# Two transformer layers with latent attention, top-1 experts and cosine mixing

A Trainium2 kernel in raw Bass, and a series of changes to it. Each change is traced through the code, then its result is given.

The kernel runs one transformer block on each of B = 4 sequences in a first loop, stores the results in `between`, and in a second loop applies a cosine-similarity mixing step followed by the same block. Each block normalises `x`, forms queries directly and keys and values through a latent projection, runs causal attention on scores built from three-part BF16 splits, and adds a top-1 expert network of 16 hidden chunks. The sync block moves data, the Pool block computes powers and splits, the scalar block copies banks, takes exponentials and applies half of the ReLUs, the tensor block multiplies and transposes, and the vector block does the remaining arithmetic. SBUF buffers are fixed, and the PSUM pairs `SC`, `W` and `A` alternate. Ordering between the blocks is by semaphores that are never reset: `Signal.at` turns the part, the loop index and a step number into a running threshold, on top of a starting count of 1 that the sync block gives every `Signal`.

## The inputs

The reference program's inputs, by name, type and shape:

~~~text
L0_attn_x: float32 [4, 512, 128]
L0_ffn_norm1_w: float32 [128]
L0_ffn_norm2_w: float32 [128]
L0_ffn_Wq: float32 [128, 128]
L0_ffn_Wdkv: float32 [64, 128]
L0_ffn_Wuk: float32 [128, 64]
L0_ffn_Wuv: float32 [128, 64]
L0_ffn_Wo: float32 [128, 128]
L0_ffn_ln_g: float32 [64]
L0_ffn_ln_b: float32 [64]
L0_ffn_gate_w: float32 [4, 128]
L0_ffn_gate_b: float32 [4]
L0_ffn_W1: float32 [4, 512, 128]
L0_ffn_b1: float32 [4, 512]
L0_ffn_W2: float32 [4, 128, 512]
L0_ffn_b2: float32 [4, 128]
~~~

## The kernel

This version passes the check below.

~~~python
from contextlib import ExitStack
import numpy as np
import concourse.bass as bass
from concourse import mybir
F32 = mybir.dt.float32
BF16 = mybir.dt.bfloat16
ALU = mybir.AluOpType
ACT = mybir.ActivationFunctionType
AX = mybir.AxisListType
P = 128
B, T, D = 4, 512, 128
NT = T // P
NH, HD = 16, 8
NPAIR = NH // 2
NG = NH // 4
LAT = 64
NE, HID = 4, 512
NC = HID // P
NCH = NE * NC
SLOT_Q = (0, 0, 0, 1, 1, 2)
SLOT_K = (0, 1, 2, 0, 1, 0)
MAXROW = 8 * len(SLOT_Q)
PCOLS = 1280
KT_AT = {0: (0, 0), 1: (512, 128), 3: (896, 384), 2: (1024, 256)}
MASKED = -1e30
SCALE = float(1.0 / np.sqrt(HD))
LN_EPS, RMS_EPS, COS_EPS = 1e-5, 1e-6, 1e-8
RECIP_CAP = 1e18
class Signal:
    def __init__(self, sem, ffn, mid=0):
        self.sem, self.ffn, self.mid = sem, ffn, mid
    def at(self, part, n):
        kind, layer, b = part
        if layer == 0:
            return b * self.ffn + n + 1
        base = B * self.ffn + n + 1 + (self.mid if kind == "ffn" else 0)
        return b * (self.ffn + self.mid) + base
DVE_FFN, DVE_MID = 18, 9
def program(nc, x_in, out, w):
    ctx = ExitStack()
    with ctx:
        def sb(name, shape, dt=F32):
            return ctx.enter_context(nc.sbuf_tensor(name, shape, dt))
        def sem(name):
            return ctx.enter_context(nc.semaphore(name))
        signals = []
        def signal(name, ffn, mid=0):
            signals.append(Signal(sem(name), ffn, mid))
            return signals[-1]
        between = nc.dram_tensor("between", [B, T, D], F32, kind="Internal").ap()
        q_parts_d = nc.dram_tensor("q_parts_d", [3, P, T], BF16, kind="Internal").ap()
        k_parts_d = nc.dram_tensor("k_parts_d", [3, P, T], BF16, kind="Internal").ap()
        nmax_d = nc.dram_tensor("nmax_d", [3 * NH, T], BF16, kind="Internal").ap()
        wq = sb("wq", [P, 2, P])
        wdkv = sb("wdkv", [P, LAT])
        wukv_raw = sb("wukv_raw", [LAT, 2 * P])
        lat_affine = sb("lat_affine", [LAT, P])
        wk = sb("wk", [P, 2, P])
        wv = sb("wv", [P, P])
        wo = sb("wo", [P, P])
        gate = sb("gate", [P, NE])
        gate_b = sb("gate_b", [P, NE])
        w1 = sb("w1", [P, NE * HID])
        w2 = sb("w2", [P, NCH, D])
        b1 = sb("b1", [P, NCH])
        b2 = sb("b2", [NE, D])
        relu_b1 = sb("relu_b1", [P, NCH])
        relu_b1_by_e = sb("relu_b1_by_e", [P, NCH, NE])
        idle_sum = sb("idle_sum", [P, 1])
        own_bias = sb("own_bias", [NE, D])
        n1w = sb("n1w", [P, 1])
        n2w = sb("n2w", [P, 1])
        lng = sb("lng", [LAT, 1])
        lnb = sb("lnb", [LAT, 1])
        cos = sb("cos", [P, T])
        sin = sb("sin", [P, T])
        ident = sb("ident", [P, P])
        ident_b = sb("ident_b", [P, P], BF16)
        mask_q = sb("mask_q", [P, P], BF16)
        mask_k = sb("mask_k", [P, P], BF16)
        sel_e = sb("sel_e", [NE, NE, P], BF16)
        rank = sb("rank", [P, NT, NE])
        half_pow = sb("half_pow", [P, 8])
        x = sb("x", [P, NT, D])
        u = sb("u", [P, NT, D + 1])
        n = sb("n", [P, NT, D])
        stats = sb("stats", [P, NT, 6])
        mv = sb("mv", [P, NT, 2])
        met = sb("met", [P, 1])
        zero = sb("zero", [P, 1])
        powin = sb("powin", [P, 8])
        powout = sb("powout", [P, 8])
        nT = sb("nT", [P, T])
        zn = sb("zn", [P, NT, P])
        znT = sb("znT", [P, T])
        rope_a = sb("rope_a", [P, 2, T])
        rope_b = sb("rope_b", [P, 2, T])
        qk = sb("qk", [P, 2, T])
        rest = sb("rest", [P, 2, T])
        parts = sb("parts", [P, 2, 3, T], BF16)
        qs = sb("qs", [P, NPAIR, T], BF16)
        kz = sb("kz", [P, NH, T], BF16)
        v = sb("v", [P, NT, NH, 32])
        nmax = sb("nmax", [P, NT, NH])
        nmax_rest = sb("nmax_rest", [P, NT, NH])
        nmax_parts = sb("nmax_parts", [P, NT, P], BF16)
        nmaxT = sb("nmaxT", [3 * NH, T], BF16)
        pT = sb("pT", [P, 2, 4, PCOLS])
        oT_raw = sb("oT_raw", [P, NG, T])
        recip = sb("recip", [P, NT, 4])
        o = sb("o", [P, NT, D])
        oT = sb("oT", [P, T])
        x2 = sb("x2", [P, NT, D])
        square = sb("square", [P, D])
        n2 = sb("n2", [P, NT, D])
        n2T = sb("n2T", [P, T])
        base = sb("base", [P, NT, D])
        logit = sb("logit", [P, NT, NE])
        top = sb("top", [P, NT])
        onehot = sb("onehot", [P, NT, NE])
        ohT = sb("ohT", [NE, T])
        ohT_b = sb("ohT_b", [NE, T], BF16)
        xe = sb("xe", [P, NE, T])
        hid = sb("hid", [P, 4, T])
        yT = sb("yT", [P, T])
        res = sb("res", [P, NT, D])
        rnorm = sb("rnorm", [P, NT])
        rnorm_w = sb("rnorm_w", [P, NT, P])
        rrow = sb("rrow", [P, T])
        sim = xe
        esim = hid
        SC = [ctx.enter_context(nc.psum_tensor(f"score{i}", [P, 2, 512], F32)) for i in range(2)]
        W = [ctx.enter_context(nc.psum_tensor(f"work{i}", [P, 512], F32)) for i in range(2)]
        A = [ctx.enter_context(nc.psum_tensor(f"accum{i}", [P, 512], F32)) for i in range(2)]
        loads = sem("loads")
        ones_loaded = sem("ones_loaded")
        setup_pe = sem("setup_pe")
        setup_dve = sem("setup_dve")
        setup_pool = sem("setup_pool")
        x_loaded = signal("x_loaded", 16, 0)
        pow_in = signal("pow_in", 3, 2)
        pow_out = signal("pow_out", 3, 2)
        dve_step = signal("dve_step", 0)
        pool_step = signal("pool_step", 6)
        n_ready = signal("n_ready", 1)
        u_ready = signal("u_ready", 1, 1)
        qk_ready = signal("qk_ready", 2)
        parts_ready = signal("parts_ready", 2)
        parts_stored = signal("parts_stored", 32)
        stacks_loaded = signal("stacks_loaded", 16 * 26)
        nmax_ready = signal("nmax_ready", 1)
        nmax_stored = signal("nmax_stored", 16)
        nmax_loaded = signal("nmax_loaded", 32)
        sc_full = [signal(f"sc_full{i}", 28) for i in range(2)]
        sc_free = [signal(f"sc_free{i}", 28) for i in range(2)]
        w_full = [signal(f"w_full{i}", 19, 3) for i in range(2)]
        w_free = [signal(f"w_free{i}", 19, 3) for i in range(2)]
        a_full = [signal(f"a_full{i}", 3 - i, 1) for i in range(2)]
        a_free = [signal(f"a_free{i}", 2, 1) for i in range(2)]
        n2_ready = signal("n2_ready", 1)
        onehot_ready = signal("onehot_ready", 1)
        y_step = signal("y_step", NCH)
        yT_ready = signal("yT_ready", 1)
        res_ready = signal("res_ready", 1)
        out_stored = signal("out_stored", 16)
        rnorm_ready = signal("rnorm_ready", 0, 1)
        mid_loaded = sem("mid_loaded")
        setup_steps = sem("setup_steps")
        exp_ready = signal("exp_ready", 0, 4)
        x_new = signal("x_new", 0, 1)
        dve_step.ffn, dve_step.mid = DVE_FFN, DVE_MID
        block = ctx.enter_context(nc.Block())
        (T_N, LATENT, Q, QR, T_Z, K, KR, V, T_NMAX) = range(9)
        T_OUT = 9
        T_O, WO, T_N2, LOGIT, T_OH = range(13, 18)
        MASK = 18
        HIDDEN = 22
        N_STEP = HIDDEN + NCH
        (T_U, RROW, DOTS) = range(3)
        def full(eng, part, k):
            eng.wait_ge(w_full[k % 2].sem, w_full[k % 2].at(part, k // 2 + 1))
        def free(eng, part, k):
            eng.wait_ge(w_free[k % 2].sem, w_free[k % 2].at(part, k // 2 + 1))
        @block.sync
        def _(sp):
            for s in signals:
                sp.sem_inc(s.sem, 1)
            for dst, src in ((wq[:, 0, :], w["WqT"]), (wdkv[:, :], w["WdkvT"]), (wukv_raw[:, 0:P], w["WukT"]),
                             (wukv_raw[:, P:], w["WuvT"]), (wo[:, :], w["WoT"]), (gate[:, :], w["gateT"]),
                             (gate_b[:, :], w["gate_b"].to_broadcast([P, NE])), (b1[:, :], w["b1T"]),
                             (b2[:, :], w["b2"]), (n1w[:, :], w["n1"]), (n2w[:, :], w["n2"]), (lng[:, :], w["ln_g"]),
                             (lnb[:, :], w["ln_b"]), (cos[:, :], w["cos"]), (sin[:, :], w["sin"]),
                             (w1[:, :], w["W1T"]), (w2[:, :, :], w["W2T"])):
                sp.dma_start(dst, src).then_inc(loads, 16)
            sp.wait_ge(setup_pool, 1)
            for j in range(2):
                rows = kz[:, :, :].rearrange("r (p j) n -> r j p n", j=2)[64 * j + MAXROW:64 * j + MAXROW + 3, j]
                sp.dma_start(rows, w["ones"]).then_inc(ones_loaded, 16)
            def ffn(part):
                _, layer, b = part
                if layer == 0:
                    sp.wait_ge(res_ready.sem, res_ready.at(part, 0))
                    sp.dma_start(x[:, :, :], x_in[b].rearrange("(t p) d -> p t d", p=P)).then_inc(x_loaded.sem, 16)
                for s, (dst, q) in enumerate(((q_parts_d, 0), (k_parts_d, 1))):
                    sp.wait_ge(parts_ready.sem, parts_ready.at(part, s + 1))
                    sp.dma_start(dst.rearrange("s p n -> p s n"), parts[:, q]).then_inc(parts_stored.sem, 16)
                for i in range(2):
                    sp.wait_ge(sc_full[i].sem, sc_full[i].at(part, 0))
                sp.wait_ge(parts_stored.sem, parts_stored.at(part, 32))
                for j in range(2):
                    r = 64 * j
                    qd = q_parts_d.rearrange("s (p j d) n -> s j d p n", j=2, d=HD)
                    kd = k_parts_d.rearrange("s (p j d) n -> s j d p n", j=2, d=HD)
                    kzj = kz[:, :, :].rearrange("r (p j) n -> r j p n", j=2)
                    for s in range(6):
                        sp.dma_start(qs[r + 8 * s:r + 8 * s + 8, :, :], qd[SLOT_Q[s], j]).then_inc(stacks_loaded.sem, 16)
                    sp.dma_start(qs[r + MAXROW:r + MAXROW + 3, :, :], w["zeros"]).then_inc(stacks_loaded.sem, 16)
                for j in range(2):
                    r = 64 * j
                    for s in range(6):
                        sp.dma_start(kzj[r + 8 * s:r + 8 * s + 8, j], kd[SLOT_K[s], j]).then_inc(stacks_loaded.sem, 16)
                free(sp, part, T_NMAX)
                sp.dma_start(nmax_d, nmaxT[:, :]).then_inc(nmax_stored.sem, 16)
                sp.wait_ge(nmax_stored.sem, nmax_stored.at(part, 16))
                for j in range(2):
                    r = 64 * j + MAXROW
                    sp.dma_start(qs[r:r + 3, :, :], nmax_d.rearrange("(s p j) n -> j s p n", s=3, j=2)[j])\
                      .then_inc(nmax_loaded.sem, 16)
                sp.wait_ge(res_ready.sem, res_ready.at(part, 1))
                dst = between if layer == 0 else out
                sp.dma_start(dst[b].rearrange("(t p) d -> p t d", p=P), res[:, :, :]).then_inc(out_stored.sem, 16)
            with sp.Fori(0, B) as b:
                ffn(("ffn", 0, b))
            sp.wait_ge(out_stored.sem, 16 * B + 1)
            with sp.Fori(0, B) as b:
                part = ("mid", 1, b)
                sp.wait_ge(res_ready.sem, res_ready.at(part, 0))
                sp.dma_start(x[:, :, :], between[b].rearrange("(t p) d -> p t d", p=P)).then_inc(mid_loaded, 16)
                ffn(("ffn", 1, b))
            sp.wait_ge(out_stored.sem, 2 * 16 * B + 1)
        @block.gpsimd
        def _(pool):
            pool.memset(half_pow[:, :], -0.5)
            pool.memset(zero[:, :], 0.0)
            pool.memset(nmax_parts[:, :, :], 0.0)
            pool.memset(ident[:, :], 0.0)
            pool.memset(ident_b[:, :], 0.0)
            pool.memset(mask_q[:, :], 0.0)
            pool.memset(mask_k[:, :], 0.0)
            pool.memset(sel_e[:, :, :], 0.0)
            pool.memset(lat_affine[:, :], 0.0)
            pool.memset(zn[:, :, :], 0.0)
            pool.memset(kz[:, :, :], 0.0)
            pool.memset(qs[:, :, :], 0.0)
            pool.memset(v[:, :, :, :], 0.0)
            for e in range(NE):
                pool.memset(rank[:, :, e:e + 1], float(NE - e))
            pool.memset(relu_b1_by_e[:, :, :], 0.0)
            pool.memset(u[:, :, D:D + 1], 1.0).then_inc(setup_pool, 1)
            pool.wait_ge(setup_pool, 1)
            pool.memset(zn[:, :, LAT:LAT + 1], 1.0)
            pool.memset(v[:, :, :, HD:HD + 1], 1.0)
            for m in (ident, ident_b):
                pool.affine_select(out=m[:, :], in_=m[:, :], compare_op=ALU.not_equal, fill=1.0, base=0,
                                   pattern=[[-1, P]], channel_multiplier=1)
            pool.affine_select(out=mask_q[:, :], in_=mask_q[:, :], compare_op=ALU.is_ge, fill=MASKED, base=0,
                               pattern=[[-1, P]], channel_multiplier=1)
            pool.affine_select(out=mask_k[:, :], in_=mask_k[:, :], compare_op=ALU.is_ge, fill=MASKED, base=0,
                               pattern=[[1, P]], channel_multiplier=-1)
            last = pool.affine_select(out=sel_e[:, :, :], in_=sel_e[:, :, :], compare_op=ALU.not_equal, fill=1.0, base=0,
                               pattern=[[-1, NE], [0, P]], channel_multiplier=1)
            last.then_inc(setup_pool, 1)
            def power(part, k, cols):
                pool.wait_ge(pow_in.sem, pow_in.at(part, k + 1))
                pool.tensor_tensor(powout[:, 0:cols], powin[:, 0:cols], half_pow[:, 0:cols], ALU.pow)\
                    .then_inc(pow_out.sem, 1)
            def split(part, s):
                zeros = zero[:, 0:1].to_broadcast([P, T])
                pool.wait_ge(parts_stored.sem, parts_stored.at(part, 0))
                pool.wait_ge(qk_ready.sem, qk_ready.at(part, s + 1))
                pool.tensor_tensor(parts[:, s, 0, :], qk[:, s, :], zeros, ALU.add).then_inc(pool_step.sem, 1)
                pool.wait_ge(pool_step.sem, pool_step.at(part, 3 * s + 1))
                pool.tensor_tensor(rest[:, s, :], qk[:, s, :], parts[:, s, 0, :], ALU.subtract).then_inc(pool_step.sem, 1)
                pool.wait_ge(pool_step.sem, pool_step.at(part, 3 * s + 2))
                pool.tensor_tensor(parts[:, s, 1, :], rest[:, s, :], zeros, ALU.add).then_inc(pool_step.sem, 1)
                pool.wait_ge(pool_step.sem, pool_step.at(part, 3 * s + 3))
                pool.tensor_tensor(parts[:, s, 2, :], rest[:, s, :], parts[:, s, 1, :], ALU.subtract)\
                    .then_inc(parts_ready.sem, 1)
            def ffn(part):
                power(part, 0, 8)
                power(part, 1, 4)
                split(part, 0)
                split(part, 1)
                power(part, 2, 4)
            with pool.Fori(0, B) as b:
                ffn(("ffn", 0, b))
            with pool.Fori(0, B) as b:
                mid = ("mid", 1, b)
                power(mid, 0, 4)
                power(mid, 1, 4)
                ffn(("ffn", 1, b))
        @block.scalar
        def _(act):
            def copy_work(part, k, dst, src):
                full(act, part, k)
                nc.scalar.activation(dst, src, ACT.Copy).then_inc(w_free[k % 2].sem, 1)
            def ffn(part):
                copy_work(part, T_N, nT[:, :], W[T_N % 2][:, :])
                copy_work(part, T_Z, znT[:, :], W[T_Z % 2][:, :])
                full(act, part, V)
                nc.scalar.activation(v[:, :, :, 0:HD],
                                     W[V % 2][:, :].rearrange("p (t h d) -> p t h d", t=NT, d=HD), ACT.Copy)\
                    .then_inc(w_free[V % 2].sem, 1)
                full(act, part, T_NMAX)
                nc.scalar.activation(nmaxT[:, :], W[T_NMAX % 2][0:3 * NH, :].bitcast(BF16)[:, 0:T], ACT.Copy)\
                    .then_inc(w_free[T_NMAX % 2].sem, 1)
                for p in range(NPAIR):
                    g, half = p // 2, 2 * (p % 2)
                    if p % 2 == 0:
                        act.wait_ge(a_full[g % 2].sem, a_full[g % 2].at(part, g // 2))
                    for z in range(3):
                        unit = 3 * p + z
                        sc = unit % 2
                        act.wait_ge(sc_full[sc].sem, sc_full[sc].at(part, 16 + unit // 2 + 1))
                        if z < 2:
                            ins = nc.scalar.activation(pT[:, g % 2, half + z, 0:1024],
                                                       SC[sc][:, :, :].rearrange("p a n -> p (a n)"), ACT.Exp, scale=SCALE)
                        else:
                            ins = nc.scalar.activation(pT[:, g % 2, half:half + 2, 1024:PCOLS],
                                                       SC[sc][:, 0, :].rearrange("p (j n) -> p j n", j=2),
                                                       ACT.Exp, scale=SCALE)
                        ins.then_inc(sc_free[sc].sem, 1)
                copy_work(part, T_O, oT[:, :], W[T_O % 2][:, :])
                copy_work(part, T_N2, n2T[:, :], W[T_N2 % 2][:, :])
                full(act, part, T_OH)
                nc.scalar.activation(ohT[:, :], W[T_OH % 2][0:NE, :], ACT.Copy)
                nc.scalar.activation(ohT_b[:, :], W[T_OH % 2][0:NE, :], ACT.Copy).then_inc(w_free[T_OH % 2].sem, 1)
                for c in range(0, NCH, 2):
                    full(act, part, HIDDEN + c)
                    if c >= 4:
                        act.wait_ge(y_step.sem, y_step.at(part, c - 3))
                    nc.scalar.activation(hid[:, c % 4, :], W[(HIDDEN + c) % 2][:, :], ACT.Relu, bias=b1[:, c:c + 1])\
                        .then_inc(w_free[(HIDDEN + c) % 2].sem, 1)
            act.wait_ge(loads, 16 * 17)
            with act.Fori(0, B) as b:
                ffn(("ffn", 0, b))
            with act.Fori(0, B) as b:
                mid = ("mid", 1, b)
                copy_work(mid, T_U, nT[:, :], W[T_U % 2][:, :])
                copy_work(mid, RROW, rrow[:, :], W[RROW % 2][:, :])
                for t in range(NT):
                    free(act, mid, DOTS + t)
                    nc.scalar.activation(esim[:, t, :], sim[:, t, :], ACT.Exp).then_inc(exp_ready.sem, 1)
                ffn(("ffn", 1, b))
        @block.tensor
        def _(pe):
            pe.wait_ge(setup_dve, 1)
            pe.matmul(W[0][:, 0:2 * P], lat_affine[:, :], wukv_raw[:, :], start=True, stop=True).then_inc(setup_pe, 1)
            for c in range(NCH):
                pe.matmul(W[1][:, 0:1], w2[:, c, :], relu_b1[:, c:c + 1], start=(c == 0), stop=(c == NCH - 1))
            for c in range(NCH):
                last = pe.matmul(A[0][0:NE, 0:D], relu_b1_by_e[:, c, :], w2[:, c, :],
                                 start=(c == 0), stop=(c == NCH - 1))
            last.then_inc(setup_pe, 1)
            pe.wait_ge(setup_dve, 2)
            def step(part, k, emit):
                f = w_free[k % 2]
                pe.wait_ge(f.sem, f.at(part, k // 2))
                emit(W[k % 2]).then_inc(w_full[k % 2].sem, 1)
            def transposes(src):
                def emit(bank):
                    for t in range(NT):
                        last = pe.transpose(bank[:, t * P:(t + 1) * P], src(t), ident[:, :])
                    return last
                return emit
            def product(lhsT, rhs, cols):
                return lambda bank: pe.matmul(bank[:, 0:cols], lhsT, rhs, start=True, stop=True)
            def by_token(src, weight, cols):
                def emit(bank):
                    for t in range(NT):
                        last = pe.matmul(bank[:, t * cols:(t + 1) * cols], src[:, t * P:(t + 1) * P], weight,
                                         start=True, stop=True)
                    return last
                return emit
            def max_unit(part, unit):
                p, qt = unit // NT, unit % NT
                sc, cols = unit % 2, (qt + 1) * P
                pe.wait_ge(sc_free[sc].sem, sc_free[sc].at(part, unit // 2))
                for j in range(2):
                    pe.matmul(SC[sc][:, j, 0:cols], qs[:, p, qt * P:(qt + 1) * P], kz[:, 2 * p + j, 0:cols],
                              start=True, stop=False)
                    last = pe.matmul(SC[sc][:, j, cols - P:cols], ident_b[:, :], mask_q[:, :], start=False, stop=True)
                last.then_inc(sc_full[sc].sem, 1)
            def key_tile(bank, at, p, h, kt):
                q0 = kt * P
                pe.matmul(bank[:, at:at + T - q0], kz[:, h, q0:q0 + P], qs[:, p, q0:T], start=True, stop=False)
                return pe.matmul(bank[:, at:at + P], ident_b[:, :], mask_k[:, :], start=False, stop=True)
            def score_unit(part, unit):
                p, z = unit // 3, unit % 3
                sc = unit % 2
                pe.wait_ge(sc_free[sc].sem, sc_free[sc].at(part, 16 + unit // 2))
                if z < 2:
                    h = 2 * p + z
                    key_tile(SC[sc][:, 0], 0, p, h, 0)
                    key_tile(SC[sc][:, 1], 0, p, h, 1)
                    last = key_tile(SC[sc][:, 1], 384, p, h, 3)
                else:
                    key_tile(SC[sc][:, 0], 0, p, 2 * p, 2)
                    last = key_tile(SC[sc][:, 0], 256, p, 2 * p + 1, 2)
                last.then_inc(sc_full[sc].sem, 1)
            def weighted_sum(part, g):
                a = g % 2
                for sc in range(2):
                    units = [q for q in range(6 * g, 6 * g + 6) if q % 2 == sc]
                    pe.wait_ge(sc_free[sc].sem, sc_free[sc].at(part, 16 + units[-1] // 2 + 1))
                pe.wait_ge(a_free[a].sem, a_free[a].at(part, g // 2))
                if g < 2:
                    last_read = (res_ready, yT_ready)[g]
                    pe.wait_ge(last_read.sem, last_read.at(part, 0))
                for i, (kt, (at, q0)) in enumerate(KT_AT.items()):
                    for j in range(4):
                        last = pe.matmul(A[a][32 * j:32 * j + 32, q0:T], v[:, kt, 4 * g + j, :],
                                         pT[:, a, j, at:at + T - q0], start=(i == 0), stop=(i == NT - 1))
                last.then_inc(a_full[a].sem, 1)
            def turn_out(part, g):
                pe.wait_ge(a_free[g % 2].sem, a_free[g % 2].at(part, g // 2 + 1))
                step(part, T_OUT + g, transposes(lambda t: oT_raw[:, g, t * P:(t + 1) * P]))
            def ffn(part):
                pe.wait_ge(n_ready.sem, n_ready.at(part, 1))
                step(part, T_N, transposes(lambda t: n[:, t, :]))
                free(pe, part, T_N)
                step(part, LATENT, by_token(nT, wdkv[:, :], LAT))
                step(part, Q, product(wq[:, 0, :], nT[:, :], T))
                free(pe, part, LATENT)
                step(part, QR, product(wq[:, 1, :], nT[:, :], T))
                step(part, T_Z, transposes(lambda t: zn[:, t, :]))
                free(pe, part, T_Z)
                step(part, K, product(wk[:, 0, :], znT[:, :], T))
                step(part, KR, product(wk[:, 1, :], znT[:, :], T))
                step(part, V, by_token(znT, wv[:, :], P))
                pe.wait_ge(stacks_loaded.sem, stacks_loaded.at(part, stacks_loaded.ffn))
                for unit in range(NPAIR * NT):
                    max_unit(part, unit)
                pe.wait_ge(nmax_ready.sem, nmax_ready.at(part, 1))
                def turn_max(bank):
                    for t in range(NT):
                        last = pe.transpose(bank[:, :].bitcast(BF16)[:, t * P:(t + 1) * P], nmax_parts[:, t, :],
                                            ident_b[:, :])
                    return last
                step(part, T_NMAX, turn_max)
                free(pe, part, V)
                pe.wait_ge(nmax_loaded.sem, nmax_loaded.at(part, 32))
                for unit in range(3 * NPAIR):
                    score_unit(part, unit)
                    if unit >= 7 and (unit - 7) % 6 == 0:
                        weighted_sum(part, (unit - 7) // 6)
                    if unit >= 10 and (unit - 10) % 6 == 0:
                        turn_out(part, (unit - 10) // 6)
                weighted_sum(part, NG - 1)
                turn_out(part, NG - 1)
                for g in (NG - 2, NG - 1):
                    free(pe, part, T_OUT + g)
                step(part, T_O, transposes(lambda t: o[:, t, :]))
                free(pe, part, T_O)
                step(part, WO, by_token(oT, wo[:, :], D))
                pe.wait_ge(n2_ready.sem, n2_ready.at(part, 1))
                step(part, T_N2, transposes(lambda t: n2[:, t, :]))
                free(pe, part, T_N2)
                step(part, LOGIT, by_token(n2T, gate[:, :], NE))
                pe.wait_ge(onehot_ready.sem, onehot_ready.at(part, 1))
                def turn_onehot(bank):
                    for t in range(NT):
                        last = pe.transpose(bank[0:NE, t * P:(t + 1) * P], onehot[:, t, :], ident[:, :])
                    return last
                step(part, T_OH, turn_onehot)
                free(pe, part, T_OH)
                for e in range(NE):
                    step(part, MASK + e, product(sel_e[:, e, :], ohT_b[:, :], T))
                pe.wait_ge(a_free[1].sem, a_free[1].at(part, 2))
                pe.matmul(A[1][:, :], own_bias[:, :], ohT[:, :], start=True, stop=False)
                def second(c):
                    free(pe, part, HIDDEN + c)
                    last = pe.matmul(A[1][:, :], w2[:, c, :], hid[:, c % 4, :], start=False, stop=(c == NCH - 1))
                    last.then_inc(y_step.sem, 1)
                for c in range(NCH):
                    if c % NC == 0:
                        free(pe, part, MASK + c // NC)
                    step(part, HIDDEN + c, product(w1[:, c * P:(c + 1) * P], xe[:, c // NC, :], T))
                    if c:
                        second(c - 1)
                second(NCH - 1)
                pe.wait_ge(yT_ready.sem, yT_ready.at(part, 1))
                for t in range(NT):
                    last = pe.transpose(A[0][:, t * P:(t + 1) * P], yT[:, t * P:(t + 1) * P], ident[:, :])
                last.then_inc(a_full[0].sem, 1)
            def mid(part):
                pe.wait_ge(u_ready.sem, u_ready.at(part, 1))
                step(part, T_U, transposes(lambda t: u[:, t, 0:D]))
                pe.wait_ge(rnorm_ready.sem, rnorm_ready.at(part, 1))
                def norm_rows(bank):
                    for t in range(NT):
                        last = pe.matmul(bank[:, t * P:(t + 1) * P], rnorm_w[:, t, :], ident[:, :], start=True, stop=True)
                    return last
                step(part, RROW, norm_rows)
                free(pe, part, T_U)
                for t in range(NT):
                    step(part, DOTS + t, product(nT[:, t * P:(t + 1) * P], nT[:, :], T))
                pe.wait_ge(exp_ready.sem, exp_ready.at(part, NT))
                for a in range(2):
                    last_read = (res_ready, yT_ready)[a]
                    pe.wait_ge(last_read.sem, last_read.at(part, 0))
                    for i in range(2):
                        q0 = (2 * a + i) * P
                        for t in range(NT):
                            last = pe.matmul(A[a][:, i * (D + 1):(i + 1) * (D + 1)], esim[:, t, q0:q0 + P], u[:, t, :],
                                             start=(t == 0), stop=(t == NT - 1))
                    last.then_inc(a_full[a].sem, 1)
            with pe.Fori(0, B) as b:
                ffn(("ffn", 0, b))
            with pe.Fori(0, B) as b:
                mid(("mid", 1, b))
                ffn(("ffn", 1, b))
        @block.vector
        def _(dve):
            V_ = nc.vector
            class Chain:
                part, n = None, 0
            def begin(part):
                Chain.part, Chain.n = part, 0
            def then(ins):
                ins.then_inc(dve_step.sem, 1)
                Chain.n += 1
                dve.wait_ge(dve_step.sem, dve_step.at(Chain.part, Chain.n))
            dve.wait_ge(loads, 16 * 17)
            dve.wait_ge(setup_pool, 2)
            dve.wait_ge(ones_loaded, 32)
            steps = [0]
            def link(ins):
                ins.then_inc(setup_steps, 1)
                steps[0] += 1
                dve.wait_ge(setup_steps, steps[0])
            V_.tensor_scalar(lat_affine[:, 0:LAT], ident[0:LAT, 0:LAT], lng[:, 0:1], None, ALU.mult)
            V_.tensor_copy(lat_affine[:, LAT:LAT + 1], lnb[:, :])
            V_.tensor_scalar(wq[:, 0, :], wq[:, 0, :], n1w[:, 0:1], None, ALU.mult)
            V_.tensor_scalar(wdkv[:, :], wdkv[:, :], n1w[:, 0:1], None, ALU.mult)
            V_.tensor_scalar(gate[:, :], gate[:, :], n2w[:, 0:1], None, ALU.mult)
            V_.tensor_scalar(w1[:, :], w1[:, :], n2w[:, 0:1], None, ALU.mult)
            link(V_.tensor_scalar(relu_b1[:, :], b1[:, :], 0.0, None, ALU.max))
            for e in range(NE):
                last = V_.tensor_copy(relu_b1_by_e[:, e * NC:(e + 1) * NC, e:e + 1],
                                      relu_b1[:, e * NC:(e + 1) * NC].rearrange("p (c o) -> p c o", o=1))
            last.then_inc(setup_dve, 1)
            dve.wait_ge(setup_pe, 1)
            V_.tensor_copy(wk[:, 0, :], W[0][:, 0:P])
            link(V_.tensor_copy(wv[:, :], W[0][:, P:2 * P]))
            for m in (wq, wk):
                src = m[:, 0, :].rearrange("p (h d) -> p h d", d=HD)
                dst = m[:, 1, :].rearrange("p (h d) -> p h d", d=HD)
                V_.tensor_scalar(dst[:, :, 0:HD // 2], src[:, :, HD // 2:HD], -1.0, None, ALU.mult)
                V_.tensor_copy(dst[:, :, HD // 2:HD], src[:, :, 0:HD // 2])
            dve.wait_ge(setup_pe, 2)
            V_.tensor_copy(idle_sum[:, :], W[1][:, 0:1])
            V_.tensor_tensor(own_bias[:, :], A[0][0:NE, 0:D], b2[:, :], ALU.add).then_inc(setup_dve, 1)
            dve.wait_ge(setup_dve, 2)
            def moments(src, cols):
                for t in range(NT):
                    ins = V_.bn_stats(stats[:, t, :], src(t))
                then(ins)
                V_.tensor_copy(met[:, :], stats[:, 0, 0:1])
                for t in range(NT):
                    ins = V_.bn_aggr(mv[:, t, :], stats[:, t, :])
                then(ins)
            def layer_norm(part, k):
                moments(lambda t: x[:, t, :], D)
                if part[0] == "ffn":
                    V_.tensor_scalar(powin[:, 4:8], mv[:, :, 1], 1.0 + RMS_EPS, RMS_EPS * LN_EPS, ALU.mult, ALU.add)
                V_.tensor_scalar(powin[:, 0:4], mv[:, :, 1], LN_EPS, None, ALU.add).then_inc(pow_in.sem, 1)
                dve.wait_ge(pow_out.sem, pow_out.at(part, k + 1))
                if part[0] == "ffn":
                    for t in range(NT):
                        ins = V_.tensor_scalar(n[:, t, :], x[:, t, :], mv[:, t, 0:1], powout[:, 4 + t:5 + t],
                                               ALU.subtract, ALU.mult)
                    ins.then_inc(n_ready.sem, 1)
                for t in range(NT):
                    ins = V_.tensor_scalar(u[:, t, 0:D], x[:, t, :], mv[:, t, 0:1], powout[:, t:t + 1],
                                           ALU.subtract, ALU.mult)
                ins.then_inc(u_ready.sem, 1)
                dve.wait_ge(u_ready.sem, u_ready.at(part, 1))
            def rope(part, s, k):
                full(dve, part, k)
                V_.tensor_tensor(rope_a[:, s, :], W[k % 2][:, :], cos[:, :], ALU.mult).then_inc(w_free[k % 2].sem, 1)
                full(dve, part, k + 1)
                V_.tensor_tensor(rope_b[:, s, :], W[(k + 1) % 2][:, :], sin[:, :], ALU.mult)\
                    .then_inc(w_free[(k + 1) % 2].sem, 1)
                free(dve, part, k)
                free(dve, part, k + 1)
                V_.tensor_tensor(qk[:, s, :], rope_a[:, s, :], rope_b[:, s, :], ALU.add).then_inc(qk_ready.sem, 1)
            def ffn(part):
                if part[1] == 0:
                    begin(part)
                    dve.wait_ge(x_loaded.sem, x_loaded.at(part, 16))
                else:
                    begin(part)
                    dve.wait_ge(x_new.sem, x_new.at(part, 0))
                layer_norm(part, 0)
                full(dve, part, LATENT)
                lat = W[LATENT % 2][:, 0:NT * LAT].rearrange("p (t c) -> p t c", t=NT)
                moments(lambda t: lat[:, t, :], LAT)
                V_.tensor_scalar(powin[:, 0:4], mv[:, :, 1], LN_EPS, None, ALU.add).then_inc(pow_in.sem, 1)
                dve.wait_ge(pow_out.sem, pow_out.at(part, 2))
                for t in range(NT):
                    ins = V_.tensor_scalar(zn[:, t, 0:LAT], lat[:, t, :], mv[:, t, 0:1], powout[:, t:t + 1],
                                           ALU.subtract, ALU.mult)
                ins.then_inc(w_free[LATENT % 2].sem, 1)
                rope(part, 0, Q)
                rope(part, 1, K)
                for unit in range(NPAIR * NT):
                    p, qt = unit // NT, unit % NT
                    sc = unit % 2
                    dve.wait_ge(sc_full[sc].sem, sc_full[sc].at(part, unit // 2 + 1))
                    V_.tensor_reduce(nmax[:, qt, 2 * p:2 * p + 2], SC[sc][:, :, 0:(qt + 1) * P], AX.X, ALU.max,
                                     negate=True).then_inc(sc_free[sc].sem, 1)
                for sc in range(2):
                    dve.wait_ge(sc_free[sc].sem, sc_free[sc].at(part, 16))
                then(V_.tensor_copy(nmax_parts[:, :, 0:NH], nmax[:, :, :]))
                then(V_.tensor_tensor(nmax_rest[:, :, :], nmax[:, :, :], nmax_parts[:, :, 0:NH], ALU.subtract))
                then(V_.tensor_copy(nmax_parts[:, :, NH:2 * NH], nmax_rest[:, :, :]))
                V_.tensor_tensor(nmax_parts[:, :, 2 * NH:3 * NH], nmax_rest[:, :, :], nmax_parts[:, :, NH:2 * NH], ALU.subtract)\
                    .then_inc(nmax_ready.sem, 1)
                def out_copy(g):
                    dve.wait_ge(a_full[g % 2].sem, a_full[g % 2].at(part, g // 2 + 1))
                    V_.tensor_copy(oT_raw[:, g, :], A[g % 2][:, :]).then_inc(a_free[g % 2].sem, 1)
                def divide(g):
                    k = T_OUT + g
                    full(dve, part, k)
                    bank = W[k % 2][:, :].rearrange("p (t j c) -> p t j c", t=NT, c=32)
                    then(V_.reciprocal(recip[:, :, :], bank[:, :, :, HD]))
                    ins = V_.tensor_tensor(o[:, :, 4 * HD * g:4 * HD * (g + 1)].rearrange("p t (j d) -> p t j d", d=HD),
                                           bank[:, :, :, 0:HD],
                                           recip[:, :, :].unsqueeze(3).to_broadcast([P, NT, 4, HD]), ALU.mult)
                    ins.then_inc(w_free[k % 2].sem, 1)
                for g in range(NG):
                    out_copy(g)
                    divide(g)
                full(dve, part, WO)
                V_.tensor_tensor(x2[:, :, :], W[WO % 2][:, :].rearrange("p (t d) -> p t d", t=NT), u[:, :, 0:D], ALU.add)\
                    .then_inc(w_free[WO % 2].sem, 1)
                free(dve, part, WO)
                for t in range(NT):
                    ins = V_.tensor_tensor_reduce(square[:, :], x2[:, t, :], x2[:, t, :], 1.0 / D, RMS_EPS,
                                                  ALU.mult, ALU.add, powin[:, t:t + 1])
                    if t == NT - 1:
                        ins.then_inc(pow_in.sem, 1)
                    else:
                        then(ins)
                V_.scalar_tensor_tensor(out=base[:, :, :], in0=x2[:, :, :], scalar=0.5, in1=x[:, :, :],
                                        op0=ALU.mult, op1=ALU.add)
                dve.wait_ge(pow_out.sem, pow_out.at(part, 3))
                for t in range(NT):
                    ins = V_.tensor_scalar(n2[:, t, :], x2[:, t, :], powout[:, t:t + 1], None, ALU.mult)
                ins.then_inc(n2_ready.sem, 1)
                full(dve, part, LOGIT)
                V_.tensor_tensor(logit[:, :, :], W[LOGIT % 2][:, 0:NT * NE].rearrange("p (t e) -> p t e", t=NT),
                                 gate_b[:, :].unsqueeze(1).to_broadcast([P, NT, NE]), ALU.add)\
                    .then_inc(w_free[LOGIT % 2].sem, 1)
                free(dve, part, LOGIT)
                for last in (False, True):
                    then(V_.tensor_reduce(top[:, :], logit[:, :, :], AX.X, ALU.max))
                    ins = V_.tensor_tensor(onehot[:, :, :], logit[:, :, :],
                                           top[:, :].unsqueeze(2).to_broadcast([P, NT, NE]), ALU.is_equal)
                    if last:
                        ins.then_inc(onehot_ready.sem, 1)
                    else:
                        then(ins)
                        then(V_.tensor_tensor(logit[:, :, :], onehot[:, :, :], rank[:, :, :], ALU.mult))
                free(dve, part, T_N2)
                for e in range(NE):
                    full(dve, part, MASK + e)
                    V_.tensor_tensor(xe[:, e, :], n2T[:, :], W[(MASK + e) % 2][:, :], ALU.mult)\
                        .then_inc(w_free[(MASK + e) % 2].sem, 1)
                for c in range(1, NCH, 2):
                    full(dve, part, HIDDEN + c)
                    if c >= 4:
                        dve.wait_ge(y_step.sem, y_step.at(part, c - 3))
                    V_.tensor_scalar(hid[:, c % 4, :], W[(HIDDEN + c) % 2][:, :], b1[:, c:c + 1], 0.0, ALU.add, ALU.max)\
                        .then_inc(w_free[(HIDDEN + c) % 2].sem, 1)
                dve.wait_ge(y_step.sem, y_step.at(part, NCH))
                V_.tensor_scalar(yT[:, :], A[1][:, :], idle_sum[:, 0:1], None, ALU.subtract).then_inc(yT_ready.sem, 1)
                dve.wait_ge(a_full[0].sem, a_full[0].at(part, 3))
                dve.wait_ge(out_stored.sem, out_stored.at(part, 0))
                V_.scalar_tensor_tensor(out=res[:, :, :], in0=A[0][:, :].rearrange("p (t d) -> p t d", t=NT), scalar=0.5,
                                        in1=base[:, :, :], op0=ALU.mult, op1=ALU.add).then_inc(res_ready.sem, 1)
                assert Chain.n == DVE_FFN, Chain.n
            def mid(part):
                b = part[2]
                begin(part)
                dve.wait_ge(mid_loaded, b * 16 + 16)
                layer_norm(part, 0)
                for t in range(NT):
                    ins = V_.tensor_tensor_reduce(square[:, :], u[:, t, 0:D], u[:, t, 0:D], 1.0, 0.0,
                                                  ALU.mult, ALU.add, powin[:, t:t + 1])
                    if t == NT - 1:
                        ins.then_inc(pow_in.sem, 1)
                    else:
                        then(ins)
                dve.wait_ge(pow_out.sem, pow_out.at(part, 2))
                then(V_.tensor_scalar(rnorm[:, :], powout[:, 0:4], RECIP_CAP, None, ALU.min))
                V_.tensor_copy(rnorm_w[:, :, :], rnorm[:, :].unsqueeze(2).to_broadcast([P, NT, P]))\
                    .then_inc(rnorm_ready.sem, 1)
                free(dve, part, RROW)
                for t in range(NT):
                    ins = V_.tensor_scalar(sim[:, t, :], rrow[:, :], rnorm[:, t:t + 1], 1.0 / COS_EPS, ALU.mult, ALU.min)
                then(ins)
                for t in range(NT):
                    full(dve, part, DOTS + t)
                    V_.tensor_tensor(sim[:, t, :], sim[:, t, :], W[(DOTS + t) % 2][:, :], ALU.mult)\
                        .then_inc(w_free[(DOTS + t) % 2].sem, 1)
                for a in range(2):
                    dve.wait_ge(a_full[a].sem, a_full[a].at(part, 1))
                    bank = A[a][:, 0:2 * (D + 1)].rearrange("p (i c) -> p i c", i=2)
                    then(V_.reciprocal(recip[:, 0, 2 * a:2 * a + 2], bank[:, :, D]))
                    for i in range(2):
                        t = 2 * a + i
                        ins = V_.scalar_tensor_tensor(out=n[:, t, :], in0=bank[:, i, 0:D], scalar=recip[:, 0, t:t + 1],
                                                      in1=u[:, t, 0:D], op0=ALU.mult, op1=ALU.add)
                    ins.then_inc(a_free[a].sem, 1)
                for a in range(2):
                    dve.wait_ge(a_free[a].sem, a_free[a].at(part, 1))
                V_.tensor_tensor(x[:, :, :], x[:, :, :], n[:, :, :], ALU.add).then_inc(x_new.sem, 1)
                assert Chain.n == DVE_MID, Chain.n
            with dve.Fori(0, B) as b:
                ffn(("ffn", 0, b))
            with dve.Fori(0, B) as b:
                mid(("mid", 1, b))
                ffn(("ffn", 1, b))
def rope_tables():
    half = HD // 2
    inv_freq = (np.float32(1.0) / np.power(np.float32(10000.0), np.arange(half, dtype=np.float32) / np.float32(half)))
    angle = np.arange(T, dtype=np.float32)[None, :] * inv_freq.astype(np.float32)[:, None]
    rows = np.tile(angle.astype(np.float64), (P // half, 1))
    return np.cos(rows).astype(np.float32), np.sin(rows).astype(np.float32)
def kernel(**inputs):
    import numpy as _np
    import concourse.bacc as _bacc
    from concourse import mybir as _mybir
    from concourse.bass_utils import run_bass_kernel_spmd as _run
    g = {k: _np.asarray(a) for k, a in inputs.items()}
    f = lambda name: g["L0_ffn_" + name]
    cos, sin = rope_tables()
    arrays = {
        "x": g["L0_attn_x"],
        "WqT": f("Wq").T, "WdkvT": f("Wdkv").T, "WukT": f("Wuk").T, "WuvT": f("Wuv").T, "WoT": f("Wo").T,
        "gateT": f("gate_w").T, "gate_b": f("gate_b").reshape(1, NE),
        "b1T": f("b1").reshape(NCH, P).T, "b2": f("b2"),
        "n1": f("norm1_w").reshape(P, 1), "n2": f("norm2_w").reshape(P, 1),
        "ln_g": f("ln_g").reshape(LAT, 1), "ln_b": f("ln_b").reshape(LAT, 1),
        "W1T": f("W1").reshape(NE * HID, D).T,
        "W2T": f("W2").transpose(0, 2, 1).reshape(NCH, P, D).transpose(1, 0, 2),
        "ones": _np.ones((3, NPAIR, T), _mybir.dt.np(BF16)), "zeros": _np.zeros((3, NPAIR, T), _mybir.dt.np(BF16)),
        "cos": cos, "sin": sin,
    }
    nc = _bacc.Bacc("TRN2", target_bir_lowering=False, num_devices=1)
    arrays = {f"in_{k}": _np.ascontiguousarray(a) for k, a in arrays.items()}
    args = {k[3:]: nc.dram_tensor(k, a.shape, _mybir.dt.from_np(a.dtype), kind="ExternalInput").ap()
            for k, a in arrays.items()}
    out = nc.dram_tensor("out_0", (B, T, D), F32, kind="ExternalOutput").ap()
    program(nc, args.pop("x"), out, args)
    r = _run(nc, [arrays], core_ids=[0])
    return r.results[0]["out_0"]
~~~

## The check

Each version is built for the chip and then run in the instruction-level simulator with its race detector on. The run must end, and the outputs must be finite and agree with the reference within bounds. A version can fail by a data race (a PSUM bank conflict among them), a semaphore race, a deadlock, NaN or inf, wrong values, a read of memory that it has not written, or a refusal by the build. The simulator fills memory that was never written with NaN and refuses most reads of bytes that still belong to an earlier tile.

## Change 1, to the kernel above

~~~diff
--- before.py
+++ after.py
@@ -231,13 +231,13 @@
                 sp.dma_start(dst[b].rearrange("(t p) d -> p t d", p=P), res[:, :, :]).then_inc(out_stored.sem, 16)
             with sp.Fori(0, B) as b:
                 ffn(("ffn", 0, b))
-            sp.wait_ge(out_stored.sem, 16 * B + 1)
+            sp.wait_ge(out_stored.sem, 16 * B)
             with sp.Fori(0, B) as b:
                 part = ("mid", 1, b)
                 sp.wait_ge(res_ready.sem, res_ready.at(part, 0))
                 sp.dma_start(x[:, :, :], between[b].rearrange("(t p) d -> p t d", p=P)).then_inc(mid_loaded, 16)
                 ffn(("ffn", 1, b))
-            sp.wait_ge(out_stored.sem, 2 * 16 * B + 1)
+            sp.wait_ge(out_stored.sem, 2 * 16 * B)
         @block.gpsimd
         def _(pool):
             pool.memset(half_pow[:, :], -0.5)
~~~

The two waits of the sync block on `out_stored`, between its loops and at its end, each ask for one count less, while `out_stored` still begins at 1. Two things are to be checked: whether the wait for `16 * B` passes only after every store into `between` has fully landed, and whether the wait for `2 * 16 * B` passes only after the last store into `out` has.

Each store of `res` carries `.then_inc(out_stored.sem, 16)`, and `sp.sem_inc(s.sem, 1)` has put 1 into `out_stored` first. The four stores into `between` therefore take the count to 17, 33, 49 and 65, while `16 * B` is 64. The Trainium skill's page "DMA: Bandwidth & Descriptors" states that a 128-partition transfer runs on 16 engines, each adding 1 when its own share has landed, and that only the full 16 means all data landed. From 49, the value 64 is reached with 15 engines of the fourth store done, so the wait can pass inside that store.

At this wait only the simulator's rule is broken. The next load reads `between[0]`, and the load of `between[3]` comes after the vector block has waited for 65 in the second loop.

The second loop's stores take the count from 65 to 129, and `2 * 16 * B` is 128. That wait can pass with one share of the last store into `out` outstanding. It stands behind the whole second loop, so the wait for 64 is met first, as a semaphore race.

Verdict: it fails with a semaphore race.

Result: the version failed with a semaphore race.

~~~text
SemaphoreRace: SP (I-188) waits for semaphore $136 out_stored >= 64, which can be met part-way through SP (I-183) (incremented it to 65): on hardware the wait may pass before all of it has landed.
~~~

## Change 2, to the kernel above

~~~diff
--- before.py
+++ after.py
@@ -32,8 +32,8 @@
     def at(self, part, n):
         kind, layer, b = part
         if layer == 0:
-            return b * self.ffn + n + 1
-        base = B * self.ffn + n + 1 + (self.mid if kind == "ffn" else 0)
+            return b * self.ffn + n
+        base = B * self.ffn + n + (self.mid if kind == "ffn" else 0)
         return b * (self.ffn + self.mid) + base
 DVE_FFN, DVE_MID = 18, 9
 def program(nc, x_in, out, w):
~~~

`Signal.at` no longer adds 1 to the thresholds it returns, while the sync block still raises every semaphore in `signals` by 1 at its start. Two things are to be checked: whether the first wait on `n_ready.at(part, 1)` can pass only after the vector block has written `n`, and whether `x_loaded.at(part, 16)` is reached only once the whole load of `x` has landed.

For layer 0 and b = 0, `n_ready.at(part, 1)` now returns 1, and `sp.sem_inc(s.sem, 1)` has already brought `n_ready` to 1. The tensor block's wait thus passes without the vector block's increment, and its transposes may read `n` unwritten. `x_loaded.at(part, 16)` returns 16, but the count runs from 1 to 17, one step per DMA engine. It reaches 16 while one of the 16 shares of `x` may still be missing.

Both places lie behind `setup_dve` reaching 2, and an earlier one decides. In the Pool block, `power(part, 0, 8)` waits for `pow_in.at(part, 1)`, now 1, which the starting count alone meets. No Pool memset covers `powin`; only the vector block writes it.

That `tensor_tensor` follows the `affine_select` which raises `setup_pool` to 2. The vector block still waits for this 2, then has two waits on the tensor block, the wait for `x` and the moments ahead of its first write to `powin`. The Pool engine reads `powin[:, 0:cols]` before anything has been stored there.

Verdict: it reads memory that it has not written, or goes out of bounds.

Result: the version read memory that it had not written, or went out of bounds.

~~~text
RuntimeError: Attempt to read data for sbuf tensor powin (id: 43) accessed memory that's uninitialized
~~~

## Change 3, to the kernel above

~~~diff
--- before.py
+++ after.py
@@ -183,8 +183,6 @@
             eng.wait_ge(w_free[k % 2].sem, w_free[k % 2].at(part, k // 2 + 1))
         @block.sync
         def _(sp):
-            for s in signals:
-                sp.sem_inc(s.sem, 1)
             for dst, src in ((wq[:, 0, :], w["WqT"]), (wdkv[:, :], w["WdkvT"]), (wukv_raw[:, 0:P], w["WukT"]),
                              (wukv_raw[:, P:], w["WuvT"]), (wo[:, :], w["WoT"]), (gate[:, :], w["gateT"]),
                              (gate_b[:, :], w["gate_b"].to_broadcast([P, NE])), (b1[:, :], w["b1T"]),
~~~

The loop in which the sync block raises every semaphore in `signals` by 1 is removed, while `Signal.at` and the two literal `out_stored` waits keep their added 1. Two things are to be checked: whether the final `out_stored` wait for `2 * 16 * B + 1` equals a count that the stores reach, and whether the first wait on `res_ready.at(part, 0)` can be met before any increment of `res_ready`.

The sync block issues four stores into `between` and four into `out`, each adding 16 to `out_stored`, so with no starting count the total is 128. The final wait asks for `2 * 16 * B + 1`, which is 129, and the wait between the loops asks for 65 where four stores give 64. Neither count can be reached, but the sync block must first get through its first loop.

There, for b = 0, `res_ready.at(part, 0)` is 0 + 0 + 1 = 1, and `res_ready` is 0. Its only increment is on the vector block's closing write of `res` in `ffn`. The setup semaphores are untouched, so the vector block finishes setup and enters `ffn`, where it waits for `x_loaded.at(part, 16)`, which is 17.

`x_loaded` is 0, because the only load that raises it stands directly behind the sync block's wait on `res_ready`. So sync waits for vector to write `res`, and vector waits for sync to load `x`. Pool needs `pow_in` at 2 and the tensor block needs `n_ready` at 2, both from the vector block, so nothing moves and the program deadlocks.

Verdict: it deadlocks.

Result: the version deadlocked.

~~~text
DeadlockException: Deadlock detected!
simulate(): machine quiescent with 11 timeline(s) still parked — deadlock:
  Core 0: DVE waits for SP, SP waits for DVE.
  The program has branches, so an instruction said to be still to come may never run.
  Core 0: DVE is stuck at I-2316 (BNStats, kernel.py:565): x_loaded (Sem105) is 0 and must be >= 17. SP I-84 (DMACopy, kernel.py:201) would add 16, but comes 1 instruction after I-3168, where SP is stuck.
  Core 0: SP is stuck at I-3168 (FusedRegOps, just before kernel.py:201): res_ready (Sem135) is 0 and must be >= 1. DVE I-2673 (TensorScalarPtr, kernel.py:689) would add 1, but comes 189 instructions after I-2316, where DVE is stuck; 1 more instruction would add to it.
[cut]
~~~
